# A change to a kernel

A Trainium2 kernel in raw Bass. Each change is traced through the code before it is run; then its result is given, and at the end why.

## The inputs

From the reference program:

~~~python
kernel_name = 'mk_gnn_preln_d1_gnn_r8_425aab'
_drawn_inputs = setup_inputs
def setup_inputs(seed: int=0):
    np.random.seed(seed)
    _w = jnp.asarray
    def _rec_inputs():
        import jax
        import jax.numpy as jnp
        _gk = jax.random.key(seed)
        x = -0.000202 + 1 * jax.random.normal(jax.random.fold_in(_gk, 1), (12500, 128), jnp.float32)
        _s = jax.random.randint(jax.random.fold_in(_gk, 2), (100000,), 0, 12500, jnp.int32)
        _d = jax.random.randint(jax.random.fold_in(_gk, 3), (100000,), 0, 12500, jnp.int32)
        _loop = jnp.arange(12500, dtype=jnp.int32)
        src = jnp.concatenate([_s, _d, _loop])
        dst = jnp.concatenate([_d, _s, _loop])
        _o = jnp.argsort(dst, stable=True)
        src = src[_o]
        dst = dst[_o]
        edge_attr_16 = 0.000254156 + 0.999948 * jax.random.normal(jax.random.fold_in(_gk, 11), (212500, 16), jnp.float32)
        return (x, src, dst, edge_attr_16)
    x, src, dst, edge_attr_16 = _rec_inputs()
    def _L0_gnn_setup():
        import jax, jax.numpy as jnp
        import numpy as np
        N, E = (6250, 100000)
        D, ED, L = (128, 16, 3)
        key = jax.random.key(seed)
        ks = jax.random.split(key, 16)
        inp = {'x': jax.random.normal(ks[0], (N, D), jnp.float32), 'edge_index': jax.random.randint(ks[1], (2, E), 0, N, jnp.int64), 'edge_attr': jax.random.normal(ks[2], (E, ED), jnp.float32), 'enc_w': jax.random.normal(ks[3], (D, D), jnp.float32) / np.sqrt(D), 'enc_b': jnp.zeros((D,), jnp.float32), 'edge_w': jax.random.normal(ks[4], (L, ED, D), jnp.float32) / np.sqrt(ED), 'edge_b': jnp.zeros((L, D), jnp.float32), 'mlp_w1': jax.random.normal(ks[5], (L, D, 2 * D), jnp.float32) / np.sqrt(D), 'mlp_b1': jnp.zeros((L, 2 * D), jnp.float32), 'mlp_w2': jax.random.normal(ks[6], (L, 2 * D, D), jnp.float32) / np.sqrt(2 * D), 'mlp_b2': jnp.zeros((L, D), jnp.float32), 'eps': jnp.zeros((L,), jnp.float32), 'out_w': jax.random.normal(ks[7], (D * (L + 1), D), jnp.float32) / np.sqrt(D * (L + 1)), 'out_b': jnp.zeros((D,), jnp.float32)}
        return inp
    _L0_gnn_all = _L0_gnn_setup()
    _L0_gnn_in = {k: v for k, v in _L0_gnn_all.items() if k in ('enc_w', 'enc_b', 'edge_w', 'edge_b', 'mlp_w1', 'mlp_b1', 'mlp_w2', 'mlp_b2', 'eps', 'out_w', 'out_b')}
    del _L0_gnn_all
    return {'x': x, 'src': src, 'dst': dst, 'edge_attr_16': edge_attr_16, 'L0_gnn_enc_w': _L0_gnn_in['enc_w'], 'L0_gnn_enc_b': _L0_gnn_in['enc_b'], 'L0_gnn_edge_w': _L0_gnn_in['edge_w'], 'L0_gnn_edge_b': _L0_gnn_in['edge_b'], 'L0_gnn_mlp_w1': _L0_gnn_in['mlp_w1'], 'L0_gnn_mlp_b1': _L0_gnn_in['mlp_b1'], 'L0_gnn_mlp_w2': _L0_gnn_in['mlp_w2'], 'L0_gnn_mlp_b2': _L0_gnn_in['mlp_b2'], 'L0_gnn_eps': _L0_gnn_in['eps'], 'L0_gnn_out_w': _L0_gnn_in['out_w'], 'L0_gnn_out_b': _L0_gnn_in['out_b']}
def setup_inputs(seed=0):
    import zlib
    import numpy as np
    out = dict(_drawn_inputs(seed))
    spreads = {'L0_gnn_enc_b': (0.0, 0.1),
     'L0_gnn_edge_b': (0.0, 0.1),
     'L0_gnn_mlp_b1': (0.0, 0.1),
     'L0_gnn_mlp_b2': (0.0, 0.1),
     'L0_gnn_eps': (0.0, 0.1),
     'L0_gnn_out_b': (0.0, 0.1)}
    factors = {}
    for name, (base, spread) in spreads.items():
        noise = np.random.default_rng([zlib.crc32(name.encode()), seed]).standard_normal(out[name].shape)
        drawn = base * np.exp(spread * noise) if base else spread * noise
        out[name] = jnp.asarray(drawn.astype(out[name].dtype))
    for name, factor in factors.items():
        out[name] = (out[name] * factor).astype(out[name].dtype)
    return out
~~~

## The kernel

This version passes the check below. Parts that the changes do not touch are left out, as marked.

~~~python
import concourse.bass as bass
from concourse import mybir
from contextlib import ExitStack
P = 128
D = 128
KE = 16
WIN = 64
TG = 4
EP = P
HB = 8
RING = 16
UT = 4
UC = UT * P
XP = 20
FIRST = 8
LAST = 2
EARLY = 64
NE_PS = 3
NA_PS = 2
NHOT = 4
S0 = 32
N0 = 4
def gnn_kernel(nc, x_t, src_t, dst_t, dst_g, ea_t, enc_w, enc_b, edge_w, edge_b, w1, b1, w2, b2,
               eps, out_w, out_b, out, edges, nodes):
    f32, i32 = mybir.dt.float32, mybir.dt.int32
    ALU, ACT, AX = mybir.AluOpType, mybir.ActivationFunctionType, mybir.AxisListType
    NT = x_t.shape[1] // D
    NP = NT * P
    NI = NT // UT
    ND = (-(-nodes // P) - LAST) // UT
    NU = ND + 1
    NR = ND * UT + LAST
    NTR = -(-edges // EP)
    NG = -(-NTR // TG)
    GL = NTR - (NG - 1) * TG
    NFULL = (NG - 1) // RING
    REST = NG - NFULL * RING
    NTE = src_t.shape[1]
    NGP = NTE // TG
    NB = NGP // HB
    NBU = NG // HB
    L = w1.shape[0]
    HC = w1.shape[2] // D
    GR = 4
    KA = TG * KE + 1
    parts = [0, FIRST] + list(range(XP, NT + 1, XP))
    NPARTS = len(parts) - 1
    assert NT % XP == 0 and FIRST % UT == 0 and FIRST < XP and XP % UT == 0 and HC == 2 and NI > 8
    assert ND * UT + LAST == -(-nodes // P) and NB == -(-NG // HB) and NGP <= P * GR and NI <= NBU
    h_table = [nc.dram_tensor(f"h_table{u}", (NR * P, D), f32).ap() for u in range(2)]
    h_units = [h[0:ND * UC, :].rearrange("(i p j) d -> p i (j d)", p=P, j=UT) for h in h_table]
    h_last = [h[ND * UC:NR * P, :].rearrange("(p j) d -> p (j d)", j=LAST) for h in h_table]
    spans_dram = nc.dram_tensor("spans", (2, NGP), i32).ap()
    ctx = ExitStack()
    with ctx:
        def sb(name, shape, dt=f32):
            return ctx.enter_context(nc.sbuf_tensor(name, shape, dt))
        def sem(name):
            return ctx.enter_context(nc.semaphore(name))
        def sems(name, n):
            return [sem(f"{name}{i}") for i in range(n)]
# ... lines 62 to 64 left out
        attr = [sb(f"attr{i}", [KA, HB * EP]) for i in range(2)]
        idx = sb("idx", [P, NTE], i32)
        far_idx = sb("far_idx", [P, TG], i32)
        onehot = sb("onehot", [P, NHOT, TG, WIN])
        dst_rel = sb("dst_rel", [P, NTE])
# ... lines 70 to 72 left out
        base_row = sb("base_row", [1, NGP], i32)
# ... lines 74 to 86 left out
        iota = sb("iota", [P, WIN])
# ... lines 88 to 92 left out
        w1s = sb("w1s", [P, HC * D])
        w2s = sb("w2s", [P, HC, D])
        b1s = sb("b1s", [P, L * HC])
        b2s = sb("b2s", [P, L])
        outw = sb("outw", [P, L + 1, D])
        outb = sb("outb", [P, D])
        eps1 = sb("eps1", [P, L + 1])
        encb1 = sb("encb1", [P, 1])
        lneps = sb("lneps", [P, 1])
        first_root = sb("first_root", [P, 1])
        mean = sb("mean", [P, NT])
        dif = sb("dif", [P, NT])
        var = sb("var", [P, NT])
        vs = sb("vs", [P, NT])
        std = sb("std", [P, NT])
        rstd = sb("rstd", [P, NT])
        nmr = sb("nmr", [P, NT])
        hid = sb("hid", [P, HC, UC])
        h_t = sb("h_t", [P, UC])
# ... lines 112 to 114 left out
        encb_row = h_t[KA - 1:KA, 0:D]
        early = rows[:, 8:12, :, :].rearrange("p r t d -> p (r t d)")
        dst_n = early[0:NGP // GR, 0:GR * TG * EP].bitcast(i32).rearrange("c (g e) -> c g e", g=GR)
        below = early[0:1, 0:NB * ND].rearrange("a (b i) -> a b i", i=ND)
        dst_i = rows[:, 12:16, :, :].rearrange("p r t d -> p (r t d)")[0:EP, 0:NTE].bitcast(i32)
        hot_flat = onehot[:, :, :, :].rearrange("p r t w -> p (r t w)")
        base_all = hot_flat[:, 0:NGP].bitcast(i32)
        stats = hot_flat[:, NGP:NGP + 6 * NT].rearrange("p (t s) -> p t s", s=6)
        bank = [ctx.enter_context(nc.psum_tensor(f"bank{i}", [P, 512], f32)) for i in range(8)]
        e_ps = bank[0:NE_PS]
        agg_ps = bank[NE_PS:NE_PS + NA_PS]
        iota_ps = bank[5][:, 0:WIN]
        zh_ps, zt_ps = bank[6], bank[7]
        turn_ps, enc_ps, h_ps = bank[0:2], bank[2:4], bank[4:6]
        o0_ps = [bank[i] for i in (6, 7, 0, 1)]
        outb_ps = bank[4]
        s_par = sem("s_par")
        s_enc = sem("s_enc")
        s_edgew = sem("s_edgew")
        s_x = sems("s_x", NPARTS)
        s_dst = sem("s_dst")
# ... lines 136 to 139 left out
        s_const = sem("s_const")
# ... lines 141 to 171 left out
        stored = sem("stored")
        p_stored = sems("p_stored", 4)
        s_w = sem("s_w")
        idx_in = sem("idx_in")
        idx_late = sem("idx_late")
        attr_in = sems("attr_in", 2)
        gathered = sems("gathered", RING)
        e_done = sem("e_done")
        summed = sem("summed")
        relued = sem("relued")
        agg_done = sem("agg_done")
        added = sem("added")
        f_next, f_idx, f_attr, f_rows, f_got, f_e, f_hot, f_sum, f_msg, f_agg, f_add, f_shift, f_all = (
            sem(n) for n in ("f_next", "f_idx", "f_attr", "f_rows", "f_got", "f_e", "f_hot", "f_sum", "f_msg",
                             "f_agg", "f_add", "f_shift", "f_all"))
        s_out = sem("s_out")
        s_passed = {eng.engine: sem(f"s_passed_{name}") for name, eng in (
            ("pool", nc.gpsimd), ("act", nc.scalar), ("pe", nc.tensor), ("dve", nc.vector))}
        N_PAR = 7
        N_CONST = 10
        block = ctx.enter_context(nc.Block())
        def by_tile(cols, tiles):
            return cols.rearrange("d (p j) -> d j p", j=tiles)
        def take(eng, s, n):
            eng.wait_ge(s, n)
            eng.sem_clear(s)
        def wait_apart(eng, s, n):
            eng.wait_ge(s, n)
            eng.sem_inc(s_passed[eng.engine], 1)
        def part_ahead(i):
            return (i + 7) // (XP // UT) + 1, (i + 7) % (XP // UT)
        def by_act(i):
            part, u = part_ahead(i)
            return u in (1, 2, 3) if part < NPARTS else i % 2 == 1
        def wait_copied(eng, i):
            alike = sum(by_act(j) == by_act(i) for j in range(i + 1))
            eng.wait_ge(p_copied_a if by_act(i) else p_copied_v, alike)
        def load_extra(eng):
            eng.wait_ge(s_ready, 1)
            return eng.value_load(extra[0:1, 0:1], min_val=0, max_val=NP // WIN + 1)
        def far_passes(eng, n, one_pass, after=None, before=None):
            with eng.If(n > 0):
                if before:
                    before()
                with eng.Fori(0, n):
                    one_pass()
                if after:
                    after()
        def load_unit(eng, hb):
            return eng.value_load(unit_at[0:1, bass.ds(hb, 1)], min_val=0, max_val=ND)
        def unit_before(unit):
            return nc.s_assert_within(unit - 1, 0, ND - 1, skip_runtime_bounds_check_because=(
                "the table holds 1 to ND or 0, and 0 is branched around"))
        def real_tiles(body, k):
            return GL if isinstance(body, int) and k == REST - 1 else TG
        def uses_of_slot(slot):
            return NFULL + (slot < REST)
        def uses_of_half(half):
            return NFULL + (REST > half * HB)
        def load_left(eng):
            return eng.value_load(unit_at[0:1, NBU:NBU + 1], min_val=0, max_val=ND)
        def nodes_left(eng, first, node_body, before=None):
            with eng.If(first < ND):
                if before:
                    before()
                with eng.Fori(first, ND) as i:
                    node_body(i)
        def load_x(eng, part):
            t = slice(parts[part], parts[part + 1])
            eng.dma_start(out_acc[:, t, :], x_t[:, t.start * D:t.stop * D].rearrange("p (t d) -> p t d", d=D))\
               .then_inc(s_x[part], 16)
        @block.sync
        def _(sp):
            for i in range(NI):
                wait_copied(sp, i)
                made = p_rows[i % 4].rearrange("p t d -> p (t d)")
                if i < ND:
                    sp.dma_start(h_units[0][:, i, :], made).then_inc(p_stored[i % 4], 16)
                else:
                    sp.dma_start(h_last[0], made[:, 0:LAST * D]).then_inc(p_stored[i % 4], 16)
                if i == 12:
                    sp.dma_start(idx[0:EP, 0:EARLY], src_t[:, 0:EARLY]).then_inc(idx_in, 16)
                if i == 18:
                    sp.wait_ge(s_zeroed, 3)
                if 0 <= i - (NI - TG - 2) < TG:
                    j = i - (NI - TG - 2)
                    cols = slice(j * D, (j + 1) * D)
                    sp.dma_start(edgew[j * KE:(j + 1) * KE, :, cols], edge_w.rearrange("l k n -> k l n"))\
                      .then_inc(s_edgew, 16)
                    sp.dma_start(edgew[KA - 1:KA, :, cols], edge_b.rearrange("(a l) n -> a l n", a=1))\
                      .then_inc(s_edgew, 16)
                if i == 14:
                    sp.dma_start(encb[:, :], enc_b).then_inc(s_par, 16)
                    sp.dma_start(encb_row, enc_b.rearrange("d a -> a d")).then_inc(s_par, 16)
                    sp.dma_start(b1s[:, :], b1).then_inc(s_par, 16)
                    sp.dma_start(b2s[:, :], b2).then_inc(s_par, 16)
                if i == 16:
                    sp.dma_start(eps1[:, 0:L], eps.partition_broadcast(P)).then_inc(s_par, 16)
                    sp.dma_start(outw[:, :, :], out_w.rearrange("(l k) n -> k l n", k=D)).then_inc(s_par, 16)
                    sp.dma_start(outb[:, :], out_b.partition_broadcast(P)).then_inc(s_par, 16)
            sp.dma_start(dst_n, dst_g.rearrange("c (g e) -> c g e", g=GR)).then_inc(s_dst, 16)
            sp.dma_start(dst_i, dst_t).then_inc(s_dst_t, 16)
            sp.dma_start(idx[0:EP, EARLY:], src_t[:, EARLY:]).then_inc(idx_late, 16)
            for l in range(L):
                def far_pass():
                    with sp.Fori(0, NG) as g:
                        take(sp, f_next, 1)
                        sp.dma_start(far_idx[0:EP, :], src_t[:, bass.ds(g * TG, TG)]).then_inc(f_idx, 16)
                        sp.dma_start(attr[0][0:KA - 1, 0:EP], ea_t[:, bass.ds(g * EP, EP)]).then_inc(f_attr, 16)
                def load_attr(body, half):
                    sp.dma_start(attr[half][0:KA - 1, :], ea_t[:, bass.ds((body * 2 + half) * (HB * EP), HB * EP)])\
                      .then_inc(attr_in[half], 16)
                sp.wait_ge(e_done, l * NG + S0)
                load_attr(0, 0)
                load_attr(0, 1)
                with nc.Fori(1, NFULL, engines=(mybir.EngineType.SP,), hint_back_edge=True) as c:
                    for half in range(2):
                        sp.wait_ge(e_done, c * RING + (l * NG + half * HB + S0 - HB))
                        load_attr(c, half)
                for half in range(-(-REST // HB)):
                    sp.wait_ge(e_done, NFULL * RING + l * NG + half * HB + S0 - HB)
                    load_attr(NFULL, half)
                far_passes(sp, load_extra(sp), far_pass)
            with sp.Fori(0, ND) as i:
                sp.wait_ge(o_added, i + ((L - 1) * NU + 1 + N0))
                sp.dma_start(out[:, bass.ds(i * (UT * D), UT * D)].rearrange("p (t d) -> p t d", d=D),
                             out_acc[:, bass.ds(i * UT, UT), :]).then_inc(s_out, 16)
            sp.wait_ge(o_added, L * NU + N0)
            sp.dma_start(out[:, ND * UT * D:NR * D].rearrange("p (t d) -> p t d", d=D), out_acc[:, ND * UT:NR, :])\
              .then_inc(s_out, 16)
            sp.wait_ge(s_out, 16 * NU)
        @block.gpsimd
        def _(g):
            g.sem_inc(stored, 16)
            g.memset(ident[:, :], 0.0).then_inc(s_const, 1)
            g.iota(iota_i[:, :], pattern=[[1, WIN]], base=0, channel_multiplier=0).then_inc(s_const, 1)
            g.iota(ends_i[:, :], pattern=[[UC, ND]], base=UC, channel_multiplier=0).then_inc(s_const, 1)
            g.iota(block_i[:, :], pattern=[[1, NB]], base=0, channel_multiplier=0).then_inc(s_const, 1)
            g.memset(eps1[:, L:L + 1], 0.0).then_inc(s_const, 1)
            g.memset(lneps[:, :], 1e-5).then_inc(s_const, 1)
            g.memset(agg_t[:, NP:NP + WIN], 0.0).then_inc(s_const, 1)
            for i in range(2):
                g.memset(later_lo[i][:, NB:2 * NB], float(2 * NP)).then_inc(s_const, 1)
            g.wait_ge(s_const, N_CONST - 1)
            g.affine_select(out=ident[:, :], in_=ident[:, :], compare_op=ALU.not_equal, fill=1.0, base=0,
                            pattern=[[-1, P]], channel_multiplier=1).then_inc(s_const, 1)
            g.memset(edgew[:, :, :], 0.0).then_inc(s_zeroed, 1)
            for i in range(2):
                g.memset(attr[i][:, :], 1.0).then_inc(s_zeroed, 1)
            for i in range(NI):
                if i * UT in parts:
                    g.wait_ge(s_norm, parts.index(i * UT) + 1)
                if i >= 4:
                    g.wait_ge(p_turn, i - 3)
                for j in range(1, UT):
                    t = i * UT + j
                    last = g.tensor_scalar(p_hn[i % 4][:, j, :], out_acc[:, t, :], rstd[:, t:t + 1], nmr[:, t:t + 1],
                                           ALU.mult, ALU.add)
                last.then_inc(p_norm_g, 1)
            def gather(l, dst, index):
                return g.indirect_dma_start(dst, None, h_table[l % 2], bass.IndirectOffsetOnAxis(ap=index, axis=0))
            for u in range(4):
                g.wait_ge(p_stored[u], (NI + 3 - u) // 4 * 16)
            for l in range(L):
                if l:
                    g.wait_ge(stored, l * NU * 16 + 16)
                def far_pass():
                    with g.Fori(0, NG):
                        take(g, f_idx, 16)
                        for j in range(TG):
                            gather(l, rows[0:EP, 0, j, :], far_idx[0:EP, j:j + 1]).then_inc(f_rows, 16)
                        g.wait_ge(f_rows, 16 * TG)
                        g.inc_swdge_sem([f_rows], [16 * TG], mode="sub")
                        g.sem_inc(f_got, 1)
                for group in range(NG):
                    slot = group % RING
                    if l == 0 and group == 0:
                        g.wait_ge(idx_in, 16)
                    if l == 0 and group == EARLY // TG:
                        g.wait_ge(idx_late, 16)
                    if l == 0 and group == HB:
                        g.wait_ge(s_ready, 1)
                    if l or group >= RING:
                        g.wait_ge(agg_done, l * NG + group + 1 + S0 - RING)
                    tiles = min(TG, NTR - group * TG)
                    if tiles < TG:
                        g.inc_swdge_sem([gathered[slot]], [16 * (TG - tiles)], mode="add")
                    for t in range(group * TG, group * TG + tiles):
                        gather(l, rows[0:EP, slot, t % TG, :], idx[0:EP, t:t + 1]).then_inc(gathered[slot], 16)
                far_passes(g, load_extra(g), far_pass)
        @block.scalar
        def _(act):
            for s in (hid_ready, h_ready):
                act.sem_inc(s, N0)
            for part in range(NPARTS):
                load_x(act, part)
                if part == 1:
                    act.dma_start(encw[:, :], enc_w).then_inc(s_enc, 16)
            act.wait_ge(s_const, N_CONST)
            nc.scalar.activation(first_root[:, :], lneps[:, :], ACT.Sqrt, bias=lneps[:, 0:1])
            def roots(part):
                t = slice(parts[part], parts[part + 1])
                act.wait_ge(s_var, part + 1)
                nc.scalar.activation(std[:, t], var[:, t], ACT.Sqrt, bias=lneps[:, 0:1], scale=1.0 / D)\
                  .then_inc(s_std, 1)
            def normalise(i):
                if i * UT in parts:
                    act.wait_ge(s_norm, parts.index(i * UT) + 1)
                if i >= 4:
                    act.wait_ge(p_turn, i - 3)
                t = i * UT
                nc.scalar.activation(p_hn[i % 4][:, 0, :], out_acc[:, t, :], ACT.Relu, bias=nmr[:, t:t + 1],
                                     scale=rstd[:, t:t + 1]).then_inc(p_norm_a, 1)
            def keep_turned(i):
                act.wait_ge(p_turn, i + 1)
                nc.scalar.activation(agg_t[:, i * UC:(i + 1) * UC], turn_ps[i % 2][:, :], ACT.Relu)\
                  .then_inc(p_kept, 1)
            def copy_rows(i):
                act.wait_ge(p_h, i + 1)
                if i >= 4:
                    act.wait_ge(p_stored[i % 4], i // 4 * 16)
                nc.scalar.copy(p_rows[i % 4], h_ps[i % 2][:, :].rearrange("p (t d) -> p t d", d=D)).then_inc(p_copied_a, 1)
# ... lines 394 to 409 left out
            for i in range(NI):
# ... lines 411 to 415 left out
                if i == 4:
                    act.wait_ge(s_sp_out, 32)
                    act.dma_start(base_row[:, :], spans_dram[0:1, :]).then_inc(s_sp_in, 16)
                    act.dma_start(far_row[:, :], spans_dram[0:1, :]).then_inc(s_sp_in, 16)
                    act.dma_start(span_row[:, :], spans_dram[1:2, :]).then_inc(s_sp_in, 16)
# ... lines 421 to 432 left out
                if real.stop < (i + 1) * UC:
                    last = nc.scalar.activation(agg_t[:, real.stop:NP], enc_ps[i % 2][:, tiles * P:UC], **seed)
                last.then_inc(seeded0, 1)
            def far_pass():
                with act.Fori(0, NG):
                    take(act, f_sum, 1)
                    nc.scalar.activation(rows[0:EP, 0, :, :], rows[0:EP, 0, :, :], ACT.Relu).then_inc(f_msg, 1)
            n_far = load_extra(act)
            def load_weights(l):
                act.dma_start(w1s[:, :], w1[l, :, :]).then_inc(s_w, 16)
                act.dma_start(w2s[:, :, :], w2[l, :, :].rearrange("(c p) n -> p c n", p=D))\
                   .then_inc(s_w, 16)
            for l in range(L):
                load_weights(l)
                def relu_z(i, cols=UC):
                    n = i + l * NU
                    for c, ps in enumerate((zh_ps, zt_ps)):
                        wait_apart(act, z_done, n * HC + (c + 1 + N0))
                        nc.scalar.activation(hid[:, c, 0:cols], ps[:, 0:cols], ACT.Relu,
                                             bias=b1s[:, l * HC + c:l * HC + c + 1])\
                          .then_inc(hid_ready, 1)
                def relu_h(i, cols=UC):
                    n = i + l * NU
                    act.wait_ge(h_done, n + (1 + N0))
                    act.wait_ge(o_done, n + N0)
                    wait_apart(act, seeded, (L - 1) * NU + N0 if l == L - 1 else n + N0)
                    nc.scalar.activation(h_t[:, 0:cols], zh_ps[:, 0:cols], ACT.Relu, bias=b2s[:, l:l + 1])\
                      .then_inc(h_ready, 1)
                def store(i):
                    n = i + l * NU
                    act.wait_ge(rows_ready, n + (1 + N0))
                    act.dma_start(h_units[(l + 1) % 2][:, bass.ds(i, 1), :],
                                  h_n[:, :, :].rearrange("p t d -> p (t d)").unsqueeze(1)).then_inc(stored, 16)
                def store_last():
                    act.wait_ge(rows_ready, ND + l * NU + (1 + N0))
                    act.dma_start(h_last[(l + 1) % 2], h_n[:, 0:LAST, :].rearrange("p t d -> p (t d)"))\
                       .then_inc(stored, 16)
                def node_body(i):
                    relu_z(i)
                    relu_h(i)
                    if l < L - 1:
                        store(i)
                def edge_body(b, groups):
                    for k in range(groups):
                        half, kk = k // HB, k % HB
                        if kk == 0 and groups - k >= HB:
                            unit = load_unit(act, b * 2 + half)
                        tiles = real_tiles(b, k)
                        act.wait_ge(summed, b * RING + (l * NG + k + 1 + S0))
                        part = rows[0:EP, k, 0:tiles, :]
                        nc.scalar.activation(part, part, ACT.Relu).then_inc(relued, 1)
                        if kk in (2, 3, 5)[:3 if l < L - 1 else 2] and groups - half * HB >= HB:
                            with act.If(unit > 0):
                                (relu_z if kk == 2 else relu_h if kk == 3 else store)(unit_before(unit))
                with nc.Fori(0, NFULL, engines=(mybir.EngineType.Activation,), hint_back_edge=True) as b:
                    edge_body(b, RING)
                edge_body(NFULL, REST)
                first = load_left(act)
                far_passes(act, n_far, far_pass)
                nodes_left(act, first, node_body)
                relu_z(ND, LAST * P)
                relu_h(ND, LAST * P)
                if l < L - 1:
# ... lines 496 to 498 left out
        def _(pe):
            pe.sem_inc(e_done, S0)
            pe.sem_inc(agg_done, S0)
            for s in (z_done, h_done, tr_done, o_done):
                pe.sem_inc(s, N0)
            pe.wait_ge(s_const, N_CONST)
            def turn(i):
                pe.wait_ge(p_norm_a, i + 1)
                pe.wait_ge(p_norm_g, i + 1)
                if i >= 2:
                    pe.wait_ge(p_kept, i - 1)
                for j in range(UT):
                    last = nc.tensor.transpose(turn_ps[i % 2][:, j * P:(j + 1) * P], p_hn[i % 4][:, j, :], ident[:, :])
                last.then_inc(p_turn, 1)
            def h0_rows(i):
                pe.wait_ge(p_kept, i + 1)
                if i >= 2:
                    wait_copied(pe, i - 2)
                for j in range(UT):
                    cols = slice((i * UT + j) * P, (i * UT + j + 1) * P)
                    last = nc.tensor.matmul(h_ps[i % 2][:, j * D:(j + 1) * D], agg_t[:, cols], encw[:, :],
                                            start=True, stop=True)
                last.then_inc(p_h, 1)
            def h0_turned(i):
                if i >= 2:
                    pe.wait_ge(seeded0, i - 1)
                nc.tensor.matmul(enc_ps[i % 2][:, :], encw[:, :], agg_t[:, i * UC:(i + 1) * UC], start=True, stop=True)\
                  .then_inc(h0_enc, 1)
            def o0(i):
                pe.wait_ge(h0_ready, i + 1)
                if i >= 4:
                    pe.wait_ge(o0_added, i - 3)
                for j in range(UT):
                    last = nc.tensor.matmul(o0_ps[i % 4][:, j * D:(j + 1) * D], hid[:, i % 2, j * P:(j + 1) * P],
                                            outw[:, 0, :], start=True, stop=True)
                last.then_inc(o0_done, 1)
            turn(0)
            pe.wait_ge(s_enc, 16)
# ... lines 537 to 549 left out
            pe.wait_ge(edge_bias, 1)
            def edge_terms(dst, cols, l, tiles=TG):
                return nc.tensor.matmul(dst[0:EP, 0:tiles * D], cols, edgew[:, l, 0:tiles * D], start=True, stop=True)
            def window_sums(dst, slot, hot_slot, tiles=TG):
                for j in range(tiles):
                    last = nc.tensor.matmul(dst[:, 0:WIN], rows[0:EP, slot, j, :], onehot[0:EP, hot_slot, j, :],
                                            start=(j == 0), stop=(j == tiles - 1))
                return last
            n_far = load_extra(pe)
            for l in range(L):
                def far_pass():
                    with pe.Fori(0, NG):
                        take(pe, f_attr, 16)
                        edge_terms(e_ps[0], attr[0][:, 0:EP], l).then_inc(f_e, 1)
                        take(pe, f_hot, 1)
                        take(pe, f_msg, 1)
                        window_sums(agg_ps[0], 0, 0).then_inc(f_agg, 1)
                def node_z(i, cols=UC):
                    n = l * NU + i
                    moving = agg_t[:, bass.ds(i * UC, cols)]
                    pe.wait_ge(o_added, n + N0)
                    nc.tensor.matmul(zh_ps[:, 0:cols], w1s[:, 0:D], moving, start=True, stop=True).then_inc(z_done, 1)
                    pe.wait_ge(rows_ready, (L - 1) * NU + N0 if l == L - 1 else n + N0)
                    nc.tensor.matmul(zt_ps[:, 0:cols], w1s[:, D:2 * D], moving, start=True, stop=True).then_inc(z_done, 1)
                def node_h(i, cols=UC):
                    n = l * NU + i
                    for c in range(HC):
                        pe.wait_ge(hid_ready, n * HC + (c + 1 + N0))
                        last = nc.tensor.matmul(zh_ps[:, 0:cols], w2s[:, c, :], hid[:, c, 0:cols], start=(c == 0),
                                                stop=(c == HC - 1))
                    last.then_inc(h_done, 1)
                def node_out(i, tiles=UT):
                    n = l * NU + i
                    cols = by_tile(h_t[:, 0:tiles * P], tiles)
                    pe.wait_ge(h_ready, n + (1 + N0))
                    if l < L - 1:
                        for j in range(tiles):
                            last = nc.tensor.transpose(zt_ps[:, j * P:(j + 1) * P], cols[:, j, :], ident[:, :])
                        last.then_inc(tr_done, 1)
                    for j in range(tiles):
                        last = nc.tensor.matmul(zh_ps[:, j * D:(j + 1) * D], cols[:, j, :], outw[:, l + 1, :],
                                                start=True, stop=True)
                    last.then_inc(o_done, 1)
                def node_body(i):
                    node_z(i)
                    node_h(i)
                    node_out(i)
                pe.wait_ge(s_w, l * 32 + 32)
                def edge_body(b, groups):
                    first_group = b * RING + l * NG
                    def e_terms(k):
                        half, kk = k // HB, k % HB
                        if kk == 0:
                            wait_apart(pe, attr_in[half], (b + (l * uses_of_half(half) + 1)) * 16)
                        edge_terms(e_ps[k % NE_PS], attr[half][:, kk * EP:(kk + 1) * EP], l, real_tiles(b, k))\
                            .then_inc(e_done, 1)
                    def sums(k):
                        pe.wait_ge(relued, first_group + (k + 1))
                        window_sums(agg_ps[k % NA_PS], k, k % NHOT, real_tiles(b, k)).then_inc(agg_done, 1)
                    for k in range(min(2, groups)):
                        e_terms(k)
                    for k in range(groups):
                        half, kk = k // HB, k % HB
                        if kk == 0 and groups - k >= HB:
                            unit = load_unit(pe, b * 2 + half)
                        if k + 2 < groups:
                            e_terms(k + 2)
                        sums(k)
                        if kk in (1, 2, 3) and groups - half * HB >= HB:
                            with pe.If(unit > 0):
                                if kk == 1:
                                    wait_apart(pe, added, first_group + (half * HB + S0))
                                    node_z(unit_before(unit))
                                elif kk == 2:
                                    node_h(unit_before(unit))
                                else:
                                    node_out(unit_before(unit))
                def all_added():
                    wait_apart(pe, added, l * NG + (NG + S0))
                with nc.Fori(0, NFULL, engines=(mybir.EngineType.PE,), hint_back_edge=True) as b:
                    edge_body(b, RING)
                first = load_left(pe)
                edge_body(NFULL, REST)
                far_passes(pe, n_far, far_pass, lambda: take(pe, f_all, 1), all_added)
                nodes_left(pe, first, node_body, all_added)
                all_added()
                node_z(ND, LAST * P)
                node_h(ND, LAST * P)
                node_out(ND, LAST)
        @block.vector
        def _(dve):
            dve.sem_inc(summed, S0)
# ... lines 642 to 646 left out
            def own(ins):
                step[0] += 1
                ins.then_inc(s_step, 1)
                dve.wait_ge(s_step, step[0])
            dve.wait_ge(s_const, N_CONST)
            def tile_stats(part, first, n):
                if first == 0:
                    dve.wait_ge(s_x[part], 16)
                for t in range(parts[part] + first, parts[part] + first + n):
                    v.bn_stats(stats[:, t, :], out_acc[:, t, :]).then_inc(s_stats, 1)
            def variance(part):
                t = slice(parts[part], parts[part + 1])
                dve.wait_ge(s_stats, parts[part + 1])
                own(v.tensor_tensor(dif[:, t], stats[:, t, 1], stats[:, t, 4], ALU.subtract))
                own(v.scalar_tensor_tensor(out=dif[:, t], in0=dif[:, t], scalar=0.25 * D, in1=dif[:, t], op0=ALU.mult,
                                           op1=ALU.mult))
                own(v.tensor_tensor(vs[:, t], stats[:, t, 2], stats[:, t, 5], ALU.add))
                v.tensor_tensor(var[:, t], dif[:, t], vs[:, t], ALU.add).then_inc(s_var, 1)
                own(v.tensor_tensor(mean[:, t], stats[:, t, 1], stats[:, t, 4], ALU.add))
            def scale_and_shift(part):
                t = slice(parts[part], parts[part + 1])
                dve.wait_ge(s_std, part + 1)
                own(v.reciprocal(rstd[:, t], std[:, t]))
                v.scalar_tensor_tensor(out=nmr[:, t], in0=mean[:, t], scalar=-0.5, in1=rstd[:, t], op0=ALU.mult,
                                       op1=ALU.mult).then_inc(s_norm, 1)
            def copy_rows(i):
                dve.wait_ge(p_h, i + 1)
                if i >= 4:
                    dve.wait_ge(p_stored[i % 4], i // 4 * 16)
                v.tensor_copy(p_rows[i % 4], h_ps[i % 2][:, :].rearrange("p (t d) -> p t d", d=D)).then_inc(p_copied_v, 1)
            def find_spans():
                dve.wait_ge(s_dst, 16)
                own(v.tensor_reduce(lo[:, 0, :], dst_n, AX.X, ALU.min))
                own(v.tensor_reduce(lo[:, 1, :], dst_n, AX.X, ALU.max))
                own(v.tensor_tensor(span[:, :], lo[:, 1, :], lo[:, 0, :], ALU.subtract))
                own(v.tensor_copy(spans_i[:, 0, :], lo[:, 0, :]))
                v.tensor_copy(spans_i[:, 1, :], span[:, :]).then_inc(s_span, 1)
# ... lines 684 to 768 left out
            dve.wait_ge(outb_added, NI)
            def one_hot(slot, numbers, g, tiles=TG):
                return v.tensor_tensor(onehot[0:EP, slot, 0:tiles, :],
                                       numbers[0:EP, :].unsqueeze(1).broadcast_to([EP, tiles, WIN]),
                                       dst_rel[0:EP, bass.ds(g * TG, tiles)].unsqueeze(2).broadcast_to([EP, tiles, WIN]),
                                       ALU.is_equal)
            def load_base(table, g):
                return dve.value_load(table[0:1, bass.ds(g, 1)], min_val=0, max_val=NP)
            def add_window(base, ps):
                cols = agg_t[:, bass.ds(base, WIN)]
                return v.tensor_tensor(cols, ps[:, 0:WIN], cols, ALU.add)
            def add_terms(slot, ps, tiles=TG):
                part = rows[0:EP, slot, 0:tiles, :]
                return v.tensor_tensor(part, ps[0:EP, 0:tiles * D].rearrange("p (t d) -> p t d", d=D), part, ALU.add)
            def far_pass():
                v.tensor_scalar(iota_far[:, :], iota_far[:, :], float(WIN), None, ALU.add).then_inc(f_shift, 1)
                v.tensor_scalar(far_row[:, :], far_row[:, :], float(WIN), float(NP), ALU.add, ALU.min)\
                 .then_inc(f_shift, 1)
                take(dve, f_shift, 2)
                with dve.Fori(0, NG) as g:
                    dve.sem_inc(f_next, 1)
                    one_hot(0, iota_far[:, :], g).then_inc(f_hot, 1)
                    take(dve, f_e, 1)
                    take(dve, f_got, 1)
                    add_terms(0, e_ps[0]).then_inc(f_sum, 1)
                    base = load_base(far_row, g)
                    take(dve, f_agg, 1)
                    add_window(base, agg_ps[0]).then_inc(f_add, 1)
                    take(dve, f_add, 1)
            def windows_back():
                v.tensor_copy(iota_far[:, :], iota[:, :]).then_inc(f_shift, 1)
                v.tensor_copy(far_row[:, :], base_row[:, :]).then_inc(f_shift, 1)
                take(dve, f_shift, 2)
                dve.sem_inc(f_all, 1)
            dve.wait_ge(o0_added, NI)
            own(v.tensor_copy(iota_ps, iota[:, :]))
            dve.wait_ge(seeded0, NI)
            n_far = load_extra(dve)
            bases = [dve.alloc_register(f"base{k}") for k in range(RING)]
            for l in range(L):
                dve.wait_ge(seeded, l * NU + N0)
                def node_take(i, tiles=UT):
                    n = l * NU + i
                    if l < L - 1:
                        dve.wait_ge(tr_done, n + (1 + N0))
                        dve.wait_ge(stored, n * 16 + 16)
                        v.tensor_copy(h_n[:, 0:tiles, :], zt_ps[:, 0:tiles * P].rearrange("p (t d) -> p t d", d=D))\
                         .then_inc(rows_ready, 1)
                        v.tensor_scalar(agg_t[:, bass.ds(i * UC, tiles * P)], h_t[:, 0:tiles * P],
                                        eps1[:, l + 1:l + 2], None, ALU.mult).then_inc(seeded, 1)
                    dve.wait_ge(o_done, n + (1 + N0))
                    acc = out_acc[:, bass.ds(i * UT, tiles), :]
                    v.tensor_tensor(acc, zh_ps[:, 0:tiles * P].rearrange("p (t d) -> p t d", d=D), acc, ALU.add)\
                     .then_inc(o_added, 1)
                def edge_body(b, groups):
                    first_group = b * RING + l * NG
                    def accumulate(k):
                        base = dve.snap(bases[k], min_val=0, max_val=NP)
                        dve.wait_ge(agg_done, first_group + (k + 1 + S0))
                        dve.wait_ge(added, first_group + (k + S0))
                        add_window(base, agg_ps[k % NA_PS]).then_inc(added, 1)
                    for k in range(groups):
                        half, kk = k // HB, k % HB
                        if kk == 0:
                            if groups - k >= HB:
                                unit = load_unit(dve, b * 2 + half)
                            dve.load(bases[half * HB:(half + 1) * HB], base_row[0:1, bass.ds(b * RING + half * HB, HB)])
                        tiles = real_tiles(b, k)
                        one_hot(k % NHOT, iota_ps, b * RING + k, tiles)
                        if k >= 2:
                            accumulate(k - 2)
                        dve.wait_ge(e_done, first_group + (k + 1 + S0))
                        dve.wait_ge(gathered[k], (b + (l * uses_of_slot(k) + 1)) * (16 * TG))
                        add_terms(k, e_ps[k % NE_PS], tiles).then_inc(summed, 1)
                        if kk == 4 and groups - half * HB >= HB:
                            with dve.If(unit > 0):
                                node_take(unit_before(unit))
                    for k in range(max(groups - 2, 0), groups):
                        accumulate(k)
                with nc.Fori(0, NFULL, engines=(mybir.EngineType.DVE,), hint_back_edge=True) as b:
                    edge_body(b, RING)
                edge_body(NFULL, REST)
                first = load_left(dve)
                far_passes(dve, n_far, far_pass, windows_back, lambda: dve.wait_ge(added, l * NG + (NG + S0)))
                nodes_left(dve, first, node_take)
                node_take(ND, LAST)
def _node_order(n):
    import numpy as np
    units = (-(-n // P) - LAST) // UT
    tiles = -(-n // (P * XP)) * XP
    order = np.arange(tiles * P).reshape(tiles, P).T.copy()
    for first, count in [(i * UT, UT) for i in range(units)] + [(units * UT, LAST)]:
        order[:, first:first + count] = first * P + np.arange(P * count).reshape(P, count)
    return order
def kernel(x, src, dst, edge_attr_16, L0_gnn_enc_w, L0_gnn_enc_b, L0_gnn_edge_w, L0_gnn_edge_b, L0_gnn_mlp_w1,
# ... lines 864 to 898 left out
    args = {k: nc.dram_tensor(k, a.shape, mybir.dt.from_np(a.dtype), kind="ExternalInput").ap()
            for k, a in arrays.items()}
    args["out"] = nc.dram_tensor("out", arrays["x_t"].shape, mybir.dt.float32, kind="ExternalOutput").ap()
# ... lines 902 to 908 left out
~~~

## The check

Each version is built for the chip and then run in the instruction-level simulator with its race detector on. The run must end, and the outputs must be finite and agree with the reference within bounds. A version can fail by a data race, a semaphore race, a deadlock, NaN or inf, wrong values, a read of memory that it has not written, or a refusal by the build. The simulator fills memory that was never written with NaN and refuses most reads of bytes that still belong to an earlier tile.

## Change 1, to the kernel above

~~~diff
--- before.py
+++ after.py
@@ -15,8 +15,9 @@
 FIRST = 8
 LAST = 2
 EARLY = 64
-NE_PS = 3
+NE_PS = 4
 NA_PS = 2
+AHEAD = 3
 NHOT = 4
 S0 = 32
 N0 = 4
@@ -99,6 +100,7 @@
         eps1 = sb("eps1", [P, L + 1])
         encb1 = sb("encb1", [P, 1])
         lneps = sb("lneps", [P, 1])
+        ones = sb("ones", [P, 1])
         first_root = sb("first_root", [P, 1])
         mean = sb("mean", [P, NT])
         dif = sb("dif", [P, NT])
@@ -121,9 +123,8 @@
         base_all = hot_flat[:, 0:NGP].bitcast(i32)
         stats = hot_flat[:, NGP:NGP + 6 * NT].rearrange("p (t s) -> p t s", s=6)
         bank = [ctx.enter_context(nc.psum_tensor(f"bank{i}", [P, 512], f32)) for i in range(8)]
-        e_ps = bank[0:NE_PS]
-        agg_ps = bank[NE_PS:NE_PS + NA_PS]
-        iota_ps = bank[5][:, 0:WIN]
+        e_ps = [bank[i] for i in (0, 1, 2, 5)]
+        agg_ps = bank[3:3 + NA_PS]
         zh_ps, zt_ps = bank[6], bank[7]
         turn_ps, enc_ps, h_ps = bank[0:2], bank[2:4], bank[4:6]
         o0_ps = [bank[i] for i in (6, 7, 0, 1)]
@@ -188,7 +189,7 @@
         s_passed = {eng.engine: sem(f"s_passed_{name}") for name, eng in (
             ("pool", nc.gpsimd), ("act", nc.scalar), ("pe", nc.tensor), ("dve", nc.vector))}
         N_PAR = 7
-        N_CONST = 10
+        N_CONST = 11
         block = ctx.enter_context(nc.Block())
         def by_tile(cols, tiles):
             return cols.rearrange("d (p j) -> d j p", j=tiles)
@@ -309,6 +310,7 @@
             g.iota(block_i[:, :], pattern=[[1, NB]], base=0, channel_multiplier=0).then_inc(s_const, 1)
             g.memset(eps1[:, L:L + 1], 0.0).then_inc(s_const, 1)
             g.memset(lneps[:, :], 1e-5).then_inc(s_const, 1)
+            g.memset(ones[:, :], 1.0).then_inc(s_const, 1)
             g.memset(agg_t[:, NP:NP + WIN], 0.0).then_inc(s_const, 1)
             for i in range(2):
                 g.memset(later_lo[i][:, NB:2 * NB], float(2 * NP)).then_inc(s_const, 1)
@@ -472,6 +474,12 @@
                     relu_h(i)
                     if l < L - 1:
                         store(i)
+                def one_hot(b, k):
+                    hot = onehot[0:EP, k % NHOT, 0:real_tiles(b, k), :]
+                    for j in range(real_tiles(b, k)):
+                        nc.scalar.activation(hot[:, j, :], iota[0:EP, :], ACT.Abs, scale=-1.0,
+                                             bias=dst_rel[0:EP, bass.ds((b * RING + k) * TG + j, 1)])
+                    nc.scalar.activation(hot, hot, ACT.Relu, scale=-1.0, bias=ones[0:EP, 0:1])
                 def edge_body(b, groups):
                     for k in range(groups):
                         half, kk = k // HB, k % HB
@@ -481,9 +489,15 @@
                         act.wait_ge(summed, b * RING + (l * NG + k + 1 + S0))
                         part = rows[0:EP, k, 0:tiles, :]
                         nc.scalar.activation(part, part, ACT.Relu).then_inc(relued, 1)
-                        if kk in (2, 3, 5)[:3 if l < L - 1 else 2] and groups - half * HB >= HB:
+                        if k + 2 < groups:
+                            one_hot(b, k + 2)
+                        elif not isinstance(b, int):
+                            one_hot(b + 1, k + 2 - RING)
+                        if kk in (2, 4, 7)[:3 if l < L - 1 else 2] and groups - half * HB >= HB:
                             with act.If(unit > 0):
-                                (relu_z if kk == 2 else relu_h if kk == 3 else store)(unit_before(unit))
+                                (relu_z if kk == 2 else relu_h if kk == 4 else store)(unit_before(unit))
+                for k in range(2):
+                    one_hot(0, k)
                 with nc.Fori(0, NFULL, engines=(mybir.EngineType.Activation,), hint_back_edge=True) as b:
                     edge_body(b, RING)
                 edge_body(NFULL, REST)
@@ -595,41 +609,43 @@
                     node_h(i)
                     node_out(i)
                 pe.wait_ge(s_w, l * 32 + 32)
-                def edge_body(b, groups):
+                def e_terms(b, k):
+                    half, kk = k // HB, k % HB
+                    if kk == 0:
+                        wait_apart(pe, attr_in[half], (b + (l * uses_of_half(half) + 1)) * 16)
+                    edge_terms(e_ps[k % NE_PS], attr[half][:, kk * EP:(kk + 1) * EP], l, real_tiles(b, k))\
+                        .then_inc(e_done, 1)
+                def edge_body(b):
                     first_group = b * RING + l * NG
-                    def e_terms(k):
-                        half, kk = k // HB, k % HB
-                        if kk == 0:
-                            wait_apart(pe, attr_in[half], (b + (l * uses_of_half(half) + 1)) * 16)
-                        edge_terms(e_ps[k % NE_PS], attr[half][:, kk * EP:(kk + 1) * EP], l, real_tiles(b, k))\
-                            .then_inc(e_done, 1)
                     def sums(k):
                         pe.wait_ge(relued, first_group + (k + 1))
                         window_sums(agg_ps[k % NA_PS], k, k % NHOT, real_tiles(b, k)).then_inc(agg_done, 1)
-                    for k in range(min(2, groups)):
-                        e_terms(k)
-                    for k in range(groups):
+                    for k in range(RING):
                         half, kk = k // HB, k % HB
-                        if kk == 0 and groups - k >= HB:
+                        if kk == 0:
                             unit = load_unit(pe, b * 2 + half)
-                        if k + 2 < groups:
-                            e_terms(k + 2)
+                        if k + AHEAD < RING:
+                            e_terms(b, k + AHEAD)
+                        elif not isinstance(b, int):
+                            e_terms(b + 1, k + AHEAD - RING)
                         sums(k)
-                        if kk in (1, 2, 3) and groups - half * HB >= HB:
+                        if kk in (1, 3, 5):
                             with pe.If(unit > 0):
                                 if kk == 1:
                                     wait_apart(pe, added, first_group + (half * HB + S0))
                                     node_z(unit_before(unit))
-                                elif kk == 2:
+                                elif kk == 3:
                                     node_h(unit_before(unit))
                                 else:
                                     node_out(unit_before(unit))
                 def all_added():
                     wait_apart(pe, added, l * NG + (NG + S0))
+                for k in range(AHEAD):
+                    e_terms(0, k)
                 with nc.Fori(0, NFULL, engines=(mybir.EngineType.PE,), hint_back_edge=True) as b:
-                    edge_body(b, RING)
+                    edge_body(b)
                 first = load_left(pe)
-                edge_body(NFULL, REST)
+                edge_body(NFULL)
                 far_passes(pe, n_far, far_pass, lambda: take(pe, f_all, 1), all_added)
                 nodes_left(pe, first, node_body, all_added)
                 all_added()
@@ -801,7 +817,6 @@
                 take(dve, f_shift, 2)
                 dve.sem_inc(f_all, 1)
             dve.wait_ge(o0_added, NI)
-            own(v.tensor_copy(iota_ps, iota[:, :]))
             dve.wait_ge(seeded0, NI)
             n_far = load_extra(dve)
             bases = [dve.alloc_register(f"base{k}") for k in range(RING)]
@@ -820,34 +835,36 @@
                     acc = out_acc[:, bass.ds(i * UT, tiles), :]
                     v.tensor_tensor(acc, zh_ps[:, 0:tiles * P].rearrange("p (t d) -> p t d", d=D), acc, ALU.add)\
                      .then_inc(o_added, 1)
-                def edge_body(b, groups):
-                    first_group = b * RING + l * NG
-                    def accumulate(k):
-                        base = dve.snap(bases[k], min_val=0, max_val=NP)
-                        dve.wait_ge(agg_done, first_group + (k + 1 + S0))
-                        dve.wait_ge(added, first_group + (k + S0))
-                        add_window(base, agg_ps[k % NA_PS]).then_inc(added, 1)
-                    for k in range(groups):
-                        half, kk = k // HB, k % HB
-                        if kk == 0:
-                            if groups - k >= HB:
-                                unit = load_unit(dve, b * 2 + half)
-                            dve.load(bases[half * HB:(half + 1) * HB], base_row[0:1, bass.ds(b * RING + half * HB, HB)])
-                        tiles = real_tiles(b, k)
-                        one_hot(k % NHOT, iota_ps, b * RING + k, tiles)
-                        if k >= 2:
-                            accumulate(k - 2)
-                        dve.wait_ge(e_done, first_group + (k + 1 + S0))
-                        dve.wait_ge(gathered[k], (b + (l * uses_of_slot(k) + 1)) * (16 * TG))
-                        add_terms(k, e_ps[k % NE_PS], tiles).then_inc(summed, 1)
-                        if kk == 4 and groups - half * HB >= HB:
-                            with dve.If(unit > 0):
-                                node_take(unit_before(unit))
-                    for k in range(max(groups - 2, 0), groups):
-                        accumulate(k)
+                def accumulate(b, k):
+                    group = b * RING + l * NG
+                    base = dve.snap(bases[k], min_val=0, max_val=NP)
+                    dve.wait_ge(agg_done, group + (k + 1 + S0))
+                    dve.wait_ge(added, group + (k + S0))
+                    add_window(base, agg_ps[k % NA_PS]).then_inc(added, 1)
+                def edge_group(b, k, before):
+                    half, kk = k // HB, k % HB
+                    if kk == 0:
+                        dve.load(bases[half * HB:(half + 1) * HB], base_row[0:1, bass.ds(b * RING + half * HB, HB)])
+                    if before:
+                        accumulate(*before)
+                    dve.wait_ge(e_done, b * RING + (l * NG + k + 1 + S0))
+                    dve.wait_ge(gathered[k], (b + (l * uses_of_slot(k) + 1)) * (16 * TG))
+                    add_terms(k, e_ps[k % NE_PS], real_tiles(b, k)).then_inc(summed, 1)
+                    if kk == 6:
+                        unit = load_unit(dve, b * 2 + half)
+                        with dve.If(unit > 0):
+                            node_take(unit_before(unit))
+                for k in range(NA_PS):
+                    edge_group(0, k, None)
                 with nc.Fori(0, NFULL, engines=(mybir.EngineType.DVE,), hint_back_edge=True) as b:
-                    edge_body(b, RING)
-                edge_body(NFULL, REST)
+                    for k in range(NA_PS, RING):
+                        edge_group(b, k, (b, k - NA_PS))
+                    for k in range(NA_PS):
+                        edge_group(b + 1, k, (b, k + RING - NA_PS))
+                for k in range(NA_PS, RING):
+                    edge_group(NFULL, k, (NFULL, k - NA_PS))
+                for k in range(RING - NA_PS, RING):
+                    accumulate(NFULL, k)
                 first = load_left(dve)
                 far_passes(dve, n_far, far_pass, windows_back, lambda: dve.wait_ge(added, l * NG + (NG + S0)))
                 nodes_left(dve, first, node_take)
~~~

### Trace

1. The hunks, in order.
- Constants: `NE_PS` goes 3 to 4, and `AHEAD = 3` is new.
- `ones`, a new [P, 1] f32 tensor.
- PSUM: `e_ps` becomes banks 0, 1, 2, 5. `agg_ps` stays on banks 3, 4. `iota_ps` (bank 5) goes.
- `N_CONST` goes 10 to 11, and GpSimd gets one more memset, for `ones`.
- Scalar: new `one_hot(b, k)` makes `onehot` slot k % 4 with one Abs per tile and one in-place Relu. It runs two groups ahead. Node work moves to kk 2, 4, 7.
- Tensor: `e_terms` runs three groups ahead and across bodies. Node work moves to kk 1, 3, 5.
- Vector: the copy to `iota_ps` goes. The group loop is rotated by two groups, and `node_take` moves to kk 6.

2. Sizes. With 212500 edges, NTR = 1661, NG = 416, GL = 1, NFULL = 415 // 16 = 25 and REST = 16. The final body therefore has sixteen groups, and the new `for k in range(RING)` covers exactly those; `edge_group(NFULL, k, ...)` covers groups 2 to 15, after `edge_group(b + 1, k, ...)` in the last loop trip has done 0 and 1. Group 15 of body 25 has `real_tiles` = 1. Carried calls pass a non-int b + 1 and k of 0 to 2, which get TG tiles; body 25 is short only at k = 15, so that is right.

3. `N_CONST`. The printed increments before the wait are ident, three iotas, eps1, lneps, ones, agg_t and two later_lo: 10 = N_CONST - 1. The affine_select makes 11. `ones` is written before any engine passes `wait_ge(s_const, N_CONST)`, so its bytes are ready for Scalar.

4. Bank 5 as `e_ps[3]`. Does its first matmul collide with the encoder's use as `h_ps[1]`? The first write is `e_terms(0, 3)`. Tensor waited `attr_in[0]` at kk = 0, and that load was issued by the sync engine after `wait_copied` for every i below NI. The last copy out of bank 5 is therefore finished. No `iota_ps` reader remains: Scalar reads `iota` in SBUF, and the far pass reads `iota_far`.

5. `e_ps` reuse. At k, `e_terms(b, k + 3)` writes slot (k + 3) % 4 = (k - 1) % 4, last read by `add_terms(k - 1)`. Tensor has already passed `sums(k - 1)`, which waits for `relued`; that Relu waited for `summed`, which `add_terms(k - 1)` raises. At k = 13 the write is `e_terms(b + 1, 0)` into slot 0, after the relued of group 12, which also used slot 0. This is ordered, also across the back edge since 16 is a multiple of 4.

6. Attributes. For c, the sync engine reloads half 0 once `e_done` reaches c*16 + l*NG + S0 - 8, when groups 0 to 7 of the body before have been consumed. Tensor meets the wait for (b + 1) at k = 13, when e_done covers groups through 15, so the load is not held back. The exact `attr_in` counts stay one load apart.

7. Registers on Vector. `edge_group(b + 1, 0, (b, 14))` loads bases 0 to 7 before `accumulate(b, 14)`, which uses base 14. `edge_group(b, 8, (b, 6))` loads 8 to 15 and then uses base 6. Base 7 is used at k = 9 and base 15 at the next body's k = 1, both before being overwritten. The prologue does groups 0 and 1 of body 0, and the tail accumulates 14 and 15 of body 25. Each group appears once.

8. Deadlock, in a half with a unit. Tensor's `node_z` at kk = 1 wants `added` through the previous half. Vector adds that half's last group before `add_terms` of kk = 1, which `sums(1)` already needed. Scalar's relu_z (kk 2) follows z (kk 1); node_h (kk 3) has hid_ready; relu_h (kk 4) follows h_done; node_out (kk 5) follows h_ready; node_take (kk 6) follows tr_done; store (kk 7) follows rows_ready. Every wait points to an earlier point, and the one to two groups of lookahead do not reverse it. There is no cycle.

9. `onehot` slot reuse by Scalar. `one_hot(b, k + 2)` comes after `act.wait_ge(summed, ...)` for group k. Before raising it, Vector ran `accumulate(k - 2)` with its `agg_done` wait, so `window_sums(k - 2)` has finished reading slot (k + 2) % 4. The slot is free. Does Tensor see a finished slot? It waits `relued` of group k, attached to a Scalar instruction two groups later in the FIFO than the one-hot's Relu, so this cross-engine direction is covered by that later increment.

10. Inside `one_hot`, by neighbours on Scalar. For each j the code issues `nc.scalar.activation(hot[:, j, :], iota[0:EP, :], ACT.Abs, ...)` with no `then_inc`. Immediately afterwards comes `nc.scalar.activation(hot, hot, ACT.Relu, scale=-1.0, bias=ones[0:EP, 0:1])`. The Relu reads 4 x 64 columns per partition which the four Abs instructions have just written, and rewrites them. Is there a wait between? None is printed: no semaphore is raised by an Abs and no `act.wait_ge` stands before the Relu.

Could engine order close this? The queue is strict FIFO, but that is issue order. The Trainium skill's Vector page measures same-engine read-after-write without a semaphore as stale, naming also a ScalarE accumulator output used as the next op's `scale`; its architecture page says back-to-back order is not a data fence by itself. The last clause goes further than the skill text, which leaves the point to semaphores in general; the Scalar page adds that back-to-back ACTIVATEs overlap by about 93 ns. So the final Abs (tile 3) can still be writing when Relu starts reading. On Vector this kernel puts `own(...)` or an `added` wait between every such pair; the Scalar pair has nothing of the kind.

11. Correction to step 10: the statement attributed to the architecture page should be dropped; the overlap figure and the Vector measurement carry the point. The pair is executed at `one_hot(0, 0)` of layer 0, before any group is processed, and on every later call.

12. Arithmetic, for completeness: Abs(dst_rel - iota) and then Relu(1 - that) gives 1 on equality and 0 elsewhere for integers, so a settled result would be correct. The `bias` operand uses a dynamic [EP, 1] slice of f32 `dst_rel`; a per-partition pointer is legal, and the Trainium skill does not say whether its address may come from a register.

13. First use of `dst_rel`, `iota` and of `onehot` (aliased to `stats` and `base_all`) by Scalar: it follows `load_extra(act)`, which waits `s_ready`. The writes of `dst_rel` and the increment of `s_ready` are in left-out lines, so this ordering cannot be settled here.

14. Weighing. Banks, counts, lookahead and node stages all close. The open fault is the unsynchronised Abs-to-Relu read-after-write on `onehot`, present on every schedule at the first `one_hot` call. A race detector that checks completion should report it before values are compared. Forecast: a data race.

Verdict before the run: it fails with a data race (chance of passing: 12 in 100).

### Result

The version failed with a data race.

~~~text
RaceCondition: Single-core race (core 0)
READ(onehot) without proper synchronization with prior op WRITE(onehot) which is Activation instruction #138, but this READ is only synchronized with Activation instructions through #130.
Prior Instruction I-17115 : ACT Activation out=[dt.float32@onehot_set:[[1024, 128], [1, 64]]] in=[dt.float32@iota_set:[[64, 128], [1, 64]], dt.float32@dst_rel_set:[[1664, 128], [1, 1]], -1, 0] func=ActivationFunctionType.Abs 
Current Instruction I-17119 : ACT Activation out=[dt.float32@onehot_set:[[1024, 128], [1, 256]]] in=[dt.float32@onehot_set:[[1024, 128], [1, 256]], dt.float32@ones_set:[[1, 128], [1, 1]], -1, 0] func=ActivationFunctionType.Relu 
~~~

## Trying a fix

Step 10 found it: Relu I-17119 reads `onehot` with no wait for the Abs writes before it, among them I-17115, Activation #138, while the wait history reaches only #130. The repair needs a completion count on each group's last Abs, awaited before that Relu.

~~~diff
--- before.py
+++ after.py
@@ -181,4 +181,5 @@
         summed = sem("summed")
         relued = sem("relued")
+        hot_abs = sem("hot_abs")
         agg_done = sem("agg_done")
         added = sem("added")
@@ -478,6 +479,8 @@
                     hot = onehot[0:EP, k % NHOT, 0:real_tiles(b, k), :]
                     for j in range(real_tiles(b, k)):
-                        nc.scalar.activation(hot[:, j, :], iota[0:EP, :], ACT.Abs, scale=-1.0,
-                                             bias=dst_rel[0:EP, bass.ds((b * RING + k) * TG + j, 1)])
+                        last = nc.scalar.activation(hot[:, j, :], iota[0:EP, :], ACT.Abs, scale=-1.0,
+                                                    bias=dst_rel[0:EP, bass.ds((b * RING + k) * TG + j, 1)])
+                    last.then_inc(hot_abs, 1)
+                    act.wait_ge(hot_abs, b * RING + (l * NG + k + 1))
                     nc.scalar.activation(hot, hot, ACT.Relu, scale=-1.0, bias=ones[0:EP, 0:1])
                 def edge_body(b, groups):
~~~

Each `one_hot` call raises `hot_abs` once, on its last Abs, and waits for l * NG plus its group number plus one; 416 calls per layer keep that count exact, also for b + 1. Scalar completes in order, so the last Abs covers the earlier ones. The wait depends only on Scalar's own work, so no cycle arises. The risk is a second fault in the rotated loops or the left-out setup of `dst_rel`. Chance of passing: 77 in 100.

The patched version passed the check.

The run confirms that the missing order on `onehot` was the only fault the check had to report; the patched version was not run on a chip. The patch cures it: `last.then_inc(hot_abs, 1)` and the wait put the Relu after the Abs writes. Scalar gives up any overlap between the last Abs and that Relu, in each group. Banks, rotation and lookahead stay; no run tested those hunks alone.

## Why change 1 failed

The deciding rule comes from the message: issue order on Scalar does not order a read after a write by an earlier activation; a wait or an explicit drain must. Before the change the one-hot slots had no such pair. Vector's `one_hot` made a slot in one `is_equal` instruction, and the slot's reader, Tensor, came after it through `summed` and `relued`.

Chip: unclear. The Trainium skill's Vector page measures stale same-engine reads on Vector and for a ScalarE accumulator output used as the next `scale`, and its ScalarE page says that ACTIVATEs overlap by about 93 ns. Here the Relu reads the streamed tile of earlier activations, which is a different operand from that `scale`.

The trace in hindsight. Step 10 decided it: the message names that Relu and one of the Abs writes before it.

False in step 10: "its architecture page says back-to-back order is not a data fence by itself"; step 11 withdrew it. Also false: "`own(...)` or an `added` wait between every such pair"; the `iota_far` and `far_row` writes in `far_pass` are settled by `take(dve, f_shift, 2)`. Step 8 is wrong in "the one to two groups of lookahead": `one_hot` runs two groups ahead and `e_terms` three, by `AHEAD = 3`.

The recounted numbers hold: NTR 1661, NG 416, GL 1, NFULL 25, REST 16, and 10 + 1 for `N_CONST`. Step 13 left the order of `dst_rel` and `s_ready` open, since it rests on left-out lines. The patched version's pass, with the bank, rotation and lookahead changes kept, supports steps 4 to 9 in the simulator only.

To carry over. When a computation on one engine is split into two instructions, the second of which reads bytes that the first wrote, check that the reader comes after an explicit drain, or after a wait for a count raised by the last writer or by a later compute instruction of that engine.
